# A change to a kernel

A Trainium2 kernel in raw Bass. Each change is traced through the code before it is run; then its result is given, and at the end why.

## The inputs

From the reference program:

~~~python
kernel_name = 'mk_xattn_ffn_d2_seqx_r8_80cbb8'
~~~

The reference program's inputs, by name, type and shape:

~~~text
x: float32 [32, 64, 256]
ctx_2048: float32 [32, 64, 256]
mask_BxS2_ik0: int32 [32, 64]
L0_xattn_Wq: float32 [256, 256]
L0_xattn_Wg: float32 [256, 256]
L0_xattn_bg: float32 [256]
L0_xattn_Wkv: float32 [512, 256]
L0_xattn_Wo: float32 [256, 256]
L0_ffn_gate_w: float32 [8, 256]
L0_ffn_w_gate: float32 [8, 128, 256]
L0_ffn_w_up: float32 [8, 128, 256]
L0_ffn_w_down: float32 [8, 256, 128]
L0_ffn_sh_gate: float32 [256, 256]
L0_ffn_sh_up: float32 [256, 256]
L0_ffn_sh_down: float32 [256, 256]
L0_ffn_se_gate_w: float32 [1, 256]
L1_xattn_Wq: float32 [256, 256]
L1_xattn_bq: float32 [256]
L1_xattn_Wk: float32 [256, 256]
L1_xattn_bk: float32 [256]
L1_xattn_Wv: float32 [256, 256]
L1_xattn_bv: float32 [256]
L1_xattn_Wo: float32 [256, 256]
L1_xattn_bo: float32 [256]
L1_xattn_ln_gamma: float32 [256]
L1_xattn_ln_beta: float32 [256]
L1_xattn_residual_scale: float32 []
L1_ffn_W0: float32 [1024, 256]
L1_ffn_bias0: float32 [1024]
L1_ffn_W1: float32 [256, 1024]
L1_ffn_bias1: float32 [256]
~~~

## The kernel

This version passes the check below. Parts that the changes do not touch are left out, as marked.

~~~python
from contextlib import ExitStack
import numpy as np
import concourse.bass as bass
from concourse import mybir
F32 = mybir.dt.float32
F32R = mybir.dt.float32r
F16 = mybir.dt.float16
I32 = mybir.dt.int32
U32 = mybir.dt.uint32
ALU = mybir.AluOpType
ACT = mybir.ActivationFunctionType
AXIS = mybir.AxisListType
P = 128
BATCHES, SEQ, D = 32, 64, 256
TOKENS = BATCHES * SEQ
TILES = TOKENS // P
PER_TILE = P // SEQ
KC = D // P
HEADS, HD = 16, 16
HPC = P // HD
PAIRS = HEADS // 2
# ... lines 22 to 29 left out
VC = P + HPC
PVC = 2 * HD + 2
# ... lines 32 to 34 left out
GROUPS_SH = TOKENS // 512
# ... lines 36 to 46 stand in the diff
FFN_USED = KC * W1_COLS + (EXPERTS + SH // P) * D
# ... lines 48 to 56 left out
ARENA_F = 6784
B_T, B_Q, B_GO, B_KV, B_A, B_S, B_TA = 0, 1, 2, 3, 4, 5, 7
H_G, H_U, H_O = (3, 6), (5, 1), (4, 2)
E_T, E_GU, E_H, E_Y = 0, (1, 2), 3, (4, 5)
X_T, X_Q, X_K, X_V, X_O, X_C, X_S = 0, 1, 2, 3, 4, 5, 6
M_T, M_H, M_O = 0, 1, 5
class Slot:
    def __init__(self, at, ring, count, pair=None):
        self.at, self.ring, self.count = at, ring, count
        self.pair = at // 2 if isinstance(at, int) else pair
    def tile(self, ahead):
        t = self.at + ahead
        if isinstance(t, int) and not 0 <= t < self.count:
            return None
        return t, (self.ring + ahead) % 2
# ... lines 72 to 76 left out
    def is_at(self, at):
        return isinstance(self.at, int) and self.at == at
def slots(eng, count, first, last, body, low=4):
# ... lines 80 to 87 left out
def each_slot(first, last, body):
    for s in range(first, last + 1):
        body(Slot(s, s % 2, TILES))
def after(eng, sem, t, back=0, base=0, per=1, extra=0):
    if isinstance(t, int) and t - back < 0:
        if base:
            eng.wait_ge(sem, base)
        return
    eng.wait_ge(sem, t * per + (base + per * (1 - back) + extra))
def after_plain(eng, held, sem, t, base=0):
    value = t + (base + 1)
    if not isinstance(t, int):
        value = eng.to_reg(value)
    eng.wait_ge(*held)
    eng.wait_ge(sem, value)
def build(nc, A, out):
    xs_d = nc.dram_tensor("xs_rows", (XROWS, D), F32, kind="Internal").ap()
    ys_d = nc.dram_tensor("ys_rows", (BLOCKS * P, D), F32, kind="Internal").ap()
    with ExitStack() as ctx:
        def sb(name, shape, dt=F32):
            return ctx.enter_context(nc.sbuf_tensor(name, shape, dt))
        def sem(name):
            return ctx.enter_context(nc.semaphore(name))
# ... lines 111 to 119 left out
        af = sb("arena_f", [P, ARENA_F])
        ctx_raw = sb("ctx_raw", [P, 2, D])
        ident = sb("ident", [P, P])
# ... lines 123 to 137 left out
        st = sb("st", [P, 2, 6])
        mv = sb("mv", [P, 2, 2])
        ve = sb("ve", [P, 2])
        rstd = sb("rstd", [P, 2])
        st2 = sb("st2", [P, 2, 6])
# ... lines 143 to 150 stand in the diff
        rw_raw, rwh, rwl = sb("rw_raw", [P, KC, ROUTES]), sb("rwh", [P, KC, ROUTES], F32R), sb("rwl", [P, KC, ROUTES], F32R)
        r_st, r_mv, r_ve = sb("r_st", [P, 2, 6]), sb("r_mv", [P, TILES, 2]), sb("r_ve", [P, TILES])
        r_rstd, r_shift = sb("r_rstd", [P, TILES]), sb("r_shift", [P, TILES])
# ... lines 154 to 160 stand in the diff
        posf, posi = sb("posf", [P, 2, TILES]), sb("posi", [P, 2, TILES], U32)
# ... lines 162 to 168 left out
        PS = ctx.enter_context(nc.psum_tensor("PS", [P, 8, 512], F32))
        def carve(arena, sizes):
            at, parts = 0, []
            for n in sizes:
                parts.append(arena[:, at:at + n])
                at += n
            assert at <= arena.shape[1], at
            return parts
        def ring(ap):
            return ap.rearrange("p (r n) -> p r n", r=2)
        xTh, xTl, aTh, aTl = map(ring, carve(ar, [512] * 4))
# ... lines 180 to 182 left out
        (xn,) = map(ring, carve(af, [512]))
        _, ek, rk, eq, rq, kk, qq, thg, ag, vx, smat, az = carve(af, [512] * 9 + [2 * 2 * VC, 4 * 2 * VC, D])
        ek, rk, kk, thg, ag, vx = map(ring, (ek, rk, kk, thg, ag, vx))
        vx = [vx[:, r, :].rearrange("p (c n) -> p c n", c=2) for r in range(2)]
        smat = smat.rearrange("p (r b n) -> p r b n", r=2, b=2)
# ... lines 188 to 191 left out
        picks = raw[:, 1764:2020].rearrange("p (k t e) -> p k t e", k=2, e=EXPERTS)
# ... lines 193 to 203 stand in the diff
        _, bxh, bxl, bhh, _, bhl = carve(ar, [1024, 1024, 1024, 512, 1024, 512])
        bxh, bxl, bhh, bhl = map(ring, (bxh, bxl, bhh, bhl))
        gy = raw[:, 0:1024].rearrange("p (r k n) -> p r k n", r=2, k=2)
        _, kb, pp, cn, _, vb, dl, dn = map(ring, carve(af, [512, 1024, 2048, 512, 256, 4 * PAIRS * PVC, 512, 512]))
# ... lines 208 to 223 left out
        kvw, qw, gw, ow = (wmat(w0h, w0l, at, KC, n) for at, n in ((L0_KV, 512), (L0_Q, D), (L0_G, D), (L0_O, D)))
# ... lines 225 to 228 left out
        x_in = [sem("x_in_first"), sem("x_in_rest")]
        ident_in, const_in, late_in = sem("ident_in"), sem("const_in"), sem("late_in")
        w0_in = [sem(f"w0_in{i}") for i in range(3)]
        w0_hi, w0_lo = sem("w0_hi"), sem("w0_lo")
        ctx_in = [sem("ctx_in0"), sem("ctx_in1")]
        w_in = [sem("w_in0"), sem("w_in1")]
# ... lines 235 to 241 stand in the diff
        router_in = sem("router_weights_in")
        x_block_in = [sem(f"x_block_in{i}") for i in range(4)]
        y_stored = [sem(f"y_stored{i}") for i in range(2)]
        y_row_in = [sem(f"y_row_in{i}") for i in range(2)]
        rows_scattered, tails_zeroed = [sem(f"rows_scattered{i}") for i in range(8)], sem("tails_zeroed")
        block = ctx.enter_context(nc.Block())
        def product(out_ap, left, right, first=True, last=True):
            (lh, ll), (rh, rl) = left, right
            nc.tensor.matmul(out_ap, lh, rh, start=first, stop=False)
            nc.tensor.matmul(out_ap, lh, rl, start=False, stop=False)
            return nc.tensor.matmul(out_ap, ll, rh, start=False, stop=last)
# ... lines 253 to 279 stand in the diff
            base = LN_BASE[stage]
            after(pe, xn_ready, t, 0, base)
# ... lines 282 to 284 left out
            last.then_inc(xT_psum, 1)
        def xT_hi_step(act, stage, t, r, bank):
            base = LN_BASE[stage]
            after(act, xT_psum, t, 0, base)
            after(act, xT_lo, t, 2, base)
            nc.scalar.activation(xTh[:, :, r * P:(r + 1) * P], PS[:, bank, 0:D].rearrange("p (c t) -> p c t", c=KC),
                                 ACT.Copy).then_inc(xT_hi, 1)
        def xT_lo_step(dve, stage, t, r, bank):
            after(dve, xT_hi, t, 0, LN_BASE[stage])
            at = slice(r * P, (r + 1) * P)
            nc.vector.tensor_tensor(xTl[:, :, at], PS[:, bank, 0:D].rearrange("p (c t) -> p c t", c=KC),
                                    xTh[:, :, at].bitcast(F32), ALU.subtract).then_inc(xT_lo, 1)
# ... lines 297 to 304 left out
        def aT(r, c):
            return [w[:, r, c * P:(c + 1) * P] for w in (aTh, aTl)]
        def in_ring(eng, sems, t, r, before=0):
# ... lines 308 to 351 left out
        S0 = {n: sem("s0_" + n) for n in (
            "kv_psum", "q_psum", "g_psum", "k_exp", "k_relu", "v_ready", "q_exp", "q_relu", "gate_tanh", "k_ready", "q_ready",
            "ktv_psum", "s_ready", "attn_psum", "den", "z", "az", "ag_ready", "agT_psum", "agT_hi", "agT_lo",
            "o_psum")}
        R = {n: sem("route_" + n) for n in (
            "setup", "below", "weights_hi", "weights", "moments", "shift", "xn", "T", "hi", "lo", "psum", "scores", "top",
            "gap", "gap_e", "mix", "member", "carry", "rank_psum", "total_psum", "place", "table", "rows", "words", "tails", "first")}
# ... lines 359 to 453 left out
        def _(pool):
# ... lines 455 to 465 left out
            def route_rstd(u):
                pool.wait_ge(R["moments"], 2 * u + 2)
                nc.gpsimd.tensor_tensor(r_ve[:, u:u + 1], r_mv[:, u, 1:2], eps[:, 0:1], ALU.add).then_inc(R["shift"], 1)
                pool.wait_ge(R["shift"], 3 * u + 1)
                nc.gpsimd.tensor_tensor(r_rstd[:, u:u + 1], r_ve[:, u:u + 1], mhalf[:, 0:1],
                                        ALU.pow).then_inc(R["shift"], 1)
# ... lines 472 to 492 stand in the diff
                for k in range(2):
                    nc.gpsimd.indirect_dma_start(
# ... lines 495 to 506 stand in the diff
                for r in range(2):
# ... lines 508 to 566 left out
        def _(act):
# ... lines 568 to 577 left out
            def route_norm(u):
                act.wait_ge(R["shift"], 3 * u + 3)
                if u >= 8:
                    act.wait_ge(R["T"], u - 7)
                    act.wait_ge(rows_scattered[u % 8], 32)
                nc.scalar.activation(xn2[u % 8], x[:, u, :], ACT.Identity, bias=r_shift[:, u:u + 1],
                                     scale=r_rstd[:, u:u + 1]).then_inc(R["xn"], 1)
            def route_hi(u):
                act.wait_ge(R["T"], u + 1)
                nc.scalar.activation(xT2h[:, :, u * P:(u + 1) * P],
                                     PS[:, B_T, D:2 * D].rearrange("p (c t) -> p c t", c=KC),
                                     ACT.Copy).then_inc(R["hi"], 1)
# ... lines 590 to 596 stand in the diff
                    after(act, S0["k_ready"], t, 2)
                    nc.scalar.activation(ek[:, r, :], PS[:, B_KV, 0:D], ACT.Exp).then_inc(S0["k_exp"], 1)
                    nc.scalar.activation(rk[:, r, :], PS[:, B_KV, 0:D], ACT.Relu).then_inc(S0["k_relu"], 1)
                    after(act, S0["ktv_psum"], t, 2)
# ... lines 601 to 614 stand in the diff
                    after(act, S0["q_ready"], s.pair, 1)
                    nc.scalar.activation(eq, PS[:, B_Q, :], ACT.Exp).then_inc(S0["q_exp"], 1)
                    nc.scalar.activation(rq, PS[:, B_Q, :], ACT.Relu).then_inc(S0["q_relu"], 1)
                if tile := s.tile(0):
                    t, r = tile
                    after(act, S0["g_psum"], t)
# ... lines 621 to 650 stand in the diff
                g, m = divmod(q, 2)
                act.wait_ge(S1["h"], q + 1)
# ... lines 653 to 671 stand in the diff
                act.wait_ge(E["T"], j + 1)
                if j >= 2:
                    act.wait_ge(E["gu"], 2 * (j - 1))
                nc.scalar.activation(bxh[:, j % 2, :], PS[:, E_T, :], ACT.Copy).then_inc(E["x_hi"], 1)
# ... lines 676 to 774 left out
        def _(dve):
# ... lines 776 to 790 left out
            def setup_late():
# ... lines 792 to 799 left out
                dve.wait_ge(R["weights_hi"], 1)
                nc.vector.tensor_tensor(rwl[:, :, :], rw_raw[:, :, :], rwh[:, :, :].bitcast(F32),
                                        ALU.subtract).then_inc(R["weights"], 1)
                dve.wait_ge(R["setup"], 4)
                nc.vector.tensor_scalar(below[:, :], step[:, :], lane[:, 0:1], None, ALU.is_gt).then_inc(R["below"], 1)
                nc.vector.tensor_tensor(upto8[:, :, :], wide(iota8, 2, EXPERTS), wide(iota8, 1, EXPERTS), ALU.is_ge)
# ... lines 806 to 817 stand in the diff
            xT_lo_step(dve, 0, 1, 1, B_T)
            setup()
            split_w0(2, L0_O, L0_COLS)
            def route_stats(u):
                dve.wait_ge(x_done[0], u + 1)
# ... lines 823 to 827 left out
            def route_lo(u):
                at = slice(u * P, (u + 1) * P)
                dve.wait_ge(R["hi"], u + 1)
                nc.vector.tensor_tensor(xT2l[:, :, at], PS[:, B_T, D:2 * D].rearrange("p (c t) -> p c t", c=KC),
                                        xT2h[:, :, at].bitcast(F32), ALU.subtract).then_inc(R["lo"], 1)
            def route_top(u):
                dve.wait_ge(R["scores"], u + 1)
                nc.vector.max(top_v[:, u, :], route_sc[:, u, 0:EXPERTS]).then_inc(R["top"], 1)
                dve.wait_ge(R["top"], 2 * u + 1)
                nc.vector.max_index(top_i[:, u, :], top_v[:, u, :], route_sc[:, u, 0:EXPERTS]).then_inc(R["top"], 1)
# ... lines 838 to 858 left out
            def places(b):
                done, tiles = R["place"], slice(b * PER_BATCH, (b + 1) * PER_BATCH)
                rank = PS[:, B_TA, RANK_AT:RANK_AT + PER_BATCH * EXPERTS].rearrange("p (t e) -> p t e", e=EXPERTS)
                dve.wait_ge(R["rank_psum"], b + 1)
                nc.vector.scalar_tensor_tensor(out=place[:, tiles, :], in0=wide(iota8, 1, PER_BATCH), scalar=float(REGION),
                                               in1=rank, op0=ALU.mult, op1=ALU.add).then_inc(done, 1)
# ... lines 865 to 869 left out
# ... lines 870 to 886 stand in the diff
                    after(dve, S0["k_relu"], t)
                    after(dve, S0["ktv_psum"], t, 2)
# ... lines 889 to 911 stand in the diff
                    after(dve, S0["attn_psum"], s.at, 1)
                    nc.vector.scalar_tensor_tensor(out=qq, in0=eq, scalar=1.0, in1=rq,
                                                   op0=ALU.min, op1=ALU.add).then_inc(S0["q_ready"], 1)
                if tile := s.tile(0):
                    t, r = tile
                    after(dve, S0["ktv_psum"], t)
                    after(dve, S0["attn_psum"], t, 2)
                    for b in range(2):
# ... lines 920 to 948 stand in the diff
                                               in1=PS[:, H_G[q % 2], :], op0=ALU.add, op1=ALU.mult).then_inc(S1["a"], 1)
            def hidden(q):
                dve.wait_ge(S1["a"], q + 1)
                dve.wait_ge(S1["u_psum"], q + 1)
                nc.vector.tensor_tensor(hid[:, q % 3, :], hid[:, q % 3, :], PS[:, H_U[q % 2], :],
                                        ALU.mult).then_inc(S1["h"], 1)
            def hidden_lo(q):
                g, m = divmod(q, 2)
                dve.wait_ge(S1["h_hi"], q + 1)
                nc.vector.tensor_tensor(hTl[:, g % 2, m, :], hid[:, q % 3, :], hTh[:, g % 2, m, :].bitcast(F32),
                                        ALU.subtract).then_inc(S1["h_lo"], 1)
# ... lines 960 to 983 left out
                nc.vector.tensor_copy(tail_i[:, :], tail_f[:, :]).then_inc(R["tails"], 1)
# ... lines 985 to 1020 left out
            def result_places():
# ... lines 1022 to 1029 left out
                dve.wait_ge(R["place"], 4 * TILES // PER_BATCH)
# ... lines 1031 to 1033 left out
                nc.vector.tensor_reduce(posf[:, :, :], picked, AXIS.X,
# ... lines 1035 to 1063 stand in the diff
            add_shared(2)
            hidden(4)
# ... lines 1066 to 1162 left out
                nc.vector.tensor_tensor(sums_place(r, 1), sums, sums_place(r, 0), ALU.add).then_inc(S2["den"], 1)
# ... lines 1164 to 1255 left out
        def _(pe):
            pe.wait_ge(ident_in, 16)
            def route_T(u):
                pe.wait_ge(R["xn"], u + 1)
                if u >= 1:
                    pe.wait_ge(R["lo"], u)
                for c in range(KC):
                    last = nc.tensor.transpose(PS[:, B_T, D + c * P:D + (c + 1) * P], xn2[u % 8][:, c * P:(c + 1) * P],
                                               ident[:, :])
                last.then_inc(R["T"], 1)
# ... lines 1266 to 1272 stand in the diff
                for c in range(KC):
# ... lines 1274 to 1283 stand in the diff
                if b >= 1:
# ... lines 1285 to 1293 left out
            def total_members():
# ... lines 1295 to 1328 stand in the diff
                            last = product(PS[:, B_Q, m * 2 * P:(m + 1) * 2 * P],
# ... lines 1330 to 1332 left out
                if tile := s.tile(0):
                    t, r = tile
# ... lines 1335 to 1348 stand in the diff
                    after(pe, S0["k_ready"], t)
                    after(pe, S0["v_ready"], t)
                    after(pe, S0["s_ready"], t, 1)
                    for b in range(2):
                        for c in range(KC):
                            last = nc.tensor.matmul(PS[:, B_S + b, c * VC:(c + 1) * VC],
# ... lines 1355 to 1397 stand in the diff
                                   [w[:, c, g * 512:(g + 1) * 512] for w in (xT2h, xT2l)], c == 0, c == KC - 1)
                last.then_inc(S1[n], 1)
            def shared_out(t):
                g, at = t // 4, slice(t % 4 * P, (t % 4 + 1) * P)
# ... lines 1402 to 1427 stand in the diff
                        shared_in(2 * g + 2, part) if 2 * g + 2 < 2 * GROUPS_SH else None
# ... lines 1429 to 1676 left out
~~~

## The check

Each version is built for the chip and then run in the instruction-level simulator with its race detector on. The run must end, and the outputs must be finite and agree with the reference within bounds. A version can fail by a data race, a semaphore race, a deadlock, NaN or inf, wrong values, a read of memory that it has not written, or a refusal by the build. The simulator fills memory that was never written with NaN and refuses most reads of bytes that still belong to an earlier tile. The race detector takes semaphore waits and drains, with what follows from them, as order. Queue order serves between TensorE's matmuls and transposes, except in the row-tile case below; on another engine it does not order a compute instruction's write after an earlier compute instruction's read, whatever the distance. It also counts as data races, when nothing orders them, two engines on one PSUM bank and 32-partition quadrant, reads included; two matmuls from different row tiles of one tiling mode into one bank and quadrant; and two Pool instructions in which different Q7 cores both read or both write the same 16 partitions, the cores being counted from each operand's start partition. A wait on an engine's compute instruction covers its earlier compute instructions. Most reads of SBUF or PSUM bytes last written under another tensor's name are refused, padding included.

## Change 1, to the kernel above

~~~diff
--- before.py
+++ after.py
@@ -36,11 +36,13 @@
 RANK_AT, TOTAL_AT = 272, 304
 LOAD = 4
 PER_BATCH = 4
+SCATTER_AFTER = 10
 DOWN_MAX = (EXPERTS - 1) * D
 XROWS = EXPERTS * REGION + TAIL * P
 ROUTES = EXPERTS + 2
 ROUTER_AT = 2 * EXPERTS * EH + 2 * SH
 LN_BASE = (0, None, TILES, 2 * TILES)
+MOMENTS_BASE = (None, None, 0, TILES)
 L0_KV, L0_Q, L0_G, L0_O = 0, 2 * 512, 2 * 512 + 2 * D, 2 * 512 + 4 * D
 L0_COLS = L0_O + 2 * D
 W1_COLS = 2 * EXPERTS * EH + 2 * SH + EXPERTS + 2
@@ -143,8 +145,8 @@
         mv2 = sb("mv2", [P, 2, 2])
         ve2 = sb("ve2", [P, 2])
         rstd2 = sb("rstd2", [P, 2])
-        mhalf = sb("mhalf", [P, 1])
-        eps = sb("eps", [P, 1])
+        mhalf = sb("mhalf", [P, 2])
+        eps = sb("eps", [P, 2])
         tiny = sb("tiny", [P, 2, 80])
         top_i = sb("top_i", [P, TILES, 8], U32)
         top_f = sb("top_f", [P, 2, TILES])
@@ -154,7 +156,8 @@
         lane, step_i, step = sb("lane", [P, 1]), sb("step_i", [P, P], I32), sb("step", [P, P])
         below, ones = sb("below", [P, P]), sb("ones", [P, P])
         carry, carry_all = sb("carry", [P, EXPERTS]), sb("carry_all", [P, EXPERTS])
-        shift = sb("shift", [P, 2])
+        a_mv, a_ve = sb("a_mv", [P, TILES, 2]), sb("a_ve", [P, TILES])
+        a_rstd, a_shift = sb("a_rstd", [P, TILES]), sb("a_shift", [P, TILES])
         upto8 = sb("upto8", [P, EXPERTS, EXPERTS])
         gaps, gap_e = sb("gaps", [P, 2, TILES]), sb("gap_e", [P, 2, TILES])
         mix_d, mix, mix2 = sb("mix_d", [P, 2, TILES]), sb("mix", [P, 2, TILES]), sb("mix2", [P, TILES])
@@ -193,11 +196,11 @@
         member = raw[:, 2020:2148].rearrange("p (t e) -> p t e", e=EXPERTS)
         place = raw[:, 2148:2276].rearrange("p (t e) -> p t e", e=EXPERTS)
         picked = raw[:, 2276:2532].rearrange("p (k t e) -> p k t e", k=2, e=EXPERTS)
-        hid, cmp, zeros = carve(af, [4096, 3 * 512, 896, D])[1:]
+        _, hid, _, cmp, zeros = carve(af, [512, 3 * 512, 3584, 896, D])
         hid = hid.rearrange("p (r n) -> p r n", r=3)
         cmp = cmp[:, 0:2 * BLOCKS * EXPERTS].rearrange("p (r b e) -> p r b e", r=2, e=EXPERTS)
         hTh, hTl = (w[:, 0:2048].rearrange("p (r m n) -> p r m n", r=2, m=2) for w in (w0h, w0l))
-        _, xb, gub = carve(af, [1536, 2048, 512])
+        _, gub, _, xb = carve(af, [512, 512, 1024, 2048])
         xb = xb.rearrange("p (r b n) -> p r b n", r=4, b=2)
         gub = gub.rearrange("p (r b n) -> p r b n", r=2, b=2)
         yb = ring(raw[:, 1024:2048])
@@ -235,7 +238,7 @@
         setup_v, setup_p = sem("setup_vector"), sem("setup_pool")
         w_hi, w_lo = sem("weights_hi"), sem("weights_lo")
         ln_stats, ln_aggr, ln_var, ln_rstd = sem("ln_stats"), sem("ln_aggr"), sem("ln_var"), sem("ln_rstd")
-        ln_shift = sem("ln_shift")
+        a_moments, a_shifted = sem("a_moments"), sem("a_shifted")
         xn_ready, xT_psum, xT_hi, xT_lo = sem("xn_ready"), sem("xT_psum"), sem("xT_hi"), sem("xT_lo")
         ctx_hi, ctx_lo = sem("ctx_hi"), sem("ctx_lo")
         x_done = [sem(f"x_done{i}") for i in range(3)]
@@ -253,27 +256,25 @@
         def at_tile(t):
             return t % TILES if isinstance(t, int) else t
         def ln_stats_step(dve, stage, t, r):
-            base = LN_BASE[stage]
-            after(dve, ln_var, t, 2, base)
-            after(dve, xn_ready, t, 2, base)
+            after(dve, ln_var, t, 2, MOMENTS_BASE[stage])
+            after(dve, xn_ready, t, 2, LN_BASE[stage])
             if isinstance(t, int) and t >= TILES:
                 dve.wait_ge(x_done[stage], t - TILES + 1)
             nc.vector.bn_stats(st[:, r, :], x[:, at_tile(t), :]).then_inc(ln_stats, 1)
         def ln_aggr_step(dve, stage, t, r):
-            after_plain(dve, (x_in[0], 16), ln_stats, t, LN_BASE[stage])
+            after_plain(dve, (x_in[0], 16), ln_stats, t, MOMENTS_BASE[stage])
             nc.vector.bn_aggr(mv[:, r, :], st[:, r, :]).then_inc(ln_aggr, 1)
         def ln_rstd_step(pool, stage, t, r):
-            base = LN_BASE[stage]
+            base = MOMENTS_BASE[stage]
             after(pool, ln_aggr, t, 0, base)
             nc.gpsimd.tensor_tensor(ve[:, r:r + 1], mv[:, r, 1:2], eps[:, 0:1], ALU.add).then_inc(ln_var, 1)
             after(pool, ln_var, t, 0, base)
-            after(pool, xn_ready, t, 2, base)
+            after(pool, xn_ready, t, 2, LN_BASE[stage])
             nc.gpsimd.tensor_tensor(rstd[:, r:r + 1], ve[:, r:r + 1], mhalf[:, 0:1], ALU.pow).then_inc(ln_rstd, 1)
         def ln_norm_step(dve, stage, t, r, dst):
-            base = LN_BASE[stage]
-            after(dve, ln_rstd, t, 0, base)
-            after(dve, ln_aggr, t, 0, base)
-            after(dve, xT_psum, t, 2, base)
+            after(dve, ln_rstd, t, 0, MOMENTS_BASE[stage])
+            after(dve, ln_aggr, t, 0, MOMENTS_BASE[stage])
+            after(dve, xT_psum, t, 2, LN_BASE[stage])
             nc.vector.tensor_scalar(dst[:, r, :], x[:, at_tile(t), :], mv[:, r, 0:1], rstd[:, r:r + 1],
                                     ALU.subtract, ALU.mult).then_inc(xn_ready, 1)
         def transpose_x(pe, stage, t, r, bank):
@@ -472,21 +473,29 @@
                 pool.wait_ge(R["shift"], 3 * u + 2)
                 nc.gpsimd.tensor_scalar(r_shift[:, u:u + 1], r_mv[:, u, 0:1], r_rstd[:, u:u + 1], -1.0,
                                         ALU.mult, ALU.mult).then_inc(R["shift"], 1)
+            def pair_rstd(p):
+                tiles = slice(2 * p, 2 * p + 2)
+                pool.wait_ge(a_moments, 4 * p + 4)
+                nc.gpsimd.tensor_tensor(a_ve[:, tiles], a_mv[:, tiles, 1], eps[:, :], ALU.add).then_inc(a_shifted, 1)
+                pool.wait_ge(a_shifted, 4 * p + 1)
+                nc.gpsimd.tensor_tensor(a_rstd[:, tiles], a_ve[:, tiles], mhalf[:, :], ALU.pow).then_inc(a_shifted, 1)
+                pool.wait_ge(a_shifted, 4 * p + 2)
+                for t in range(2 * p, 2 * p + 2):
+                    nc.gpsimd.tensor_scalar(a_shift[:, t:t + 1], a_mv[:, t, 0:1], a_rstd[:, t:t + 1], -1.0,
+                                            ALU.mult, ALU.mult).then_inc(a_shifted, 1)
             def slot0(s):
+                if s.is_at(0):
+                    pair_rstd(1)
                 if tile := s.tile(-3):
                     route_rstd(tile[0])
                 if tile := s.tile(2):
-                    t, r = tile
-                    ln_rstd_step(pool, 0, t, r)
-                    pool.wait_ge(ln_rstd, t + 1)
-                    nc.gpsimd.tensor_scalar(shift[:, r:r + 1], mv[:, r, 0:1], rstd[:, r:r + 1], -1.0, ALU.mult,
-                                            ALU.mult).then_inc(ln_shift, 1)
-                if tile := s.tile(2):
                     ctx_lo_step(pool, 0, *tile, S0["kv_psum"])
+                if tile := s.tile(-SCATTER_AFTER):
+                    scatter(tile[0])
                 if tile := s.tile(0):
                     weights_lo_step(pool, 0, *tile)
-                if tile := s.tile(-2 * PER_BATCH):
-                    scatter(tile[0])
+                if s.ring == 1 and s.tile(4):
+                    pair_rstd((s.at + 3) // 2)
             def scatter(t):
                 pool.wait_ge(R["place"], 4 * (t // PER_BATCH + 1))
                 pool.wait_ge(R["xn"], t + 1)
@@ -495,12 +504,11 @@
                         out=xs_d, out_offset=bass.IndirectOffsetOnAxis(posi[:, k, t:t + 1], 0), in_=xn2[t % 8],
                         in_offset=None).then_inc(rows_scattered[t % 8], 16)
             pool.wait_ge(setup_p, 5)
-            for t in range(2):
-                ln_rstd_step(pool, 0, t, t)
+            pair_rstd(0)
             for t in range(2):
                 ctx_lo_step(pool, 0, t, t, S0["kv_psum"])
-            each_slot(0, TILES + PER_BATCH, slot0)
-            for t in range(TILES - PER_BATCH + 1, TILES):
+            each_slot(0, TILES + 2, slot0)
+            for t in range(TILES + 3 - SCATTER_AFTER, TILES):
                 scatter(t)
             def values_setup():
                 pool.wait_ge(S1["h_lo"], 2 * GROUPS_SH)
@@ -590,7 +598,27 @@
             def route_scores(u):
                 act.wait_ge(R["psum"], u + 1)
                 nc.scalar.activation(route_sc[:, u, :], PS[:, B_TA, D:D + ROUTES], ACT.Copy).then_inc(R["scores"], 1)
+            def norm(t):
+                act.wait_ge(a_shifted, 4 * (t // 2) + 4)
+                act.wait_ge(xT_psum, t - 1)
+                nc.scalar.activation(xn[:, t % 2, :], x[:, t, :], ACT.Identity, bias=a_shift[:, t:t + 1],
+                                     scale=a_rstd[:, t:t + 1]).then_inc(xn_ready, 1)
+            def attended_hi(t):
+                act.wait_ge(S0["agT_psum"], t + 1)
+                if t >= 2:
+                    act.wait_ge(S0["o_psum"], t - 1)
+                    act.wait_ge(S0["agT_lo"], t - 1)
+                nc.scalar.activation(aTh[:, t % 2, :], PS[:, B_TA, 0:D], ACT.Copy).then_inc(S0["agT_hi"], 1)
             def slot0(s):
+                if s.at >= 1 and (tile := s.tile(1)):
+                    if s.at >= 5:
+                        act.wait_ge(R["T"], s.at - 4)
+                    after(act, S0["g_psum"], tile[0], 2)
+                    xT_hi_step(act, 0, *tile, B_T)
+                if tile := s.tile(-5):
+                    route_hi(tile[0])
+                if tile := s.tile(-2):
+                    attended_hi(tile[0])
                 if tile := s.tile(0):
                     t, r = tile
                     after(act, S0["kv_psum"], t)
@@ -601,14 +629,11 @@
                     act.wait_ge(setup_p, 5)
                     nc.scalar.activation(vx[r][:, :, 0:P], PS[:, B_KV, D:2 * D].rearrange("p (c n) -> p c n", c=2),
                                          ACT.Copy).then_inc(S0["v_ready"], 1)
-                if tile := s.tile(-3):
-                    route_norm(tile[0])
+                if s.is_at(1):
+                    act.wait_ge(router_in, 16 * KC)
+                    nc.scalar.activation(rwh[:, :, :], rw_raw[:, :, :], ACT.Copy).then_inc(R["weights_hi"], 1)
                 if tile := s.tile(2):
-                    t, r = tile
-                    act.wait_ge(ln_shift, t - 1)
-                    act.wait_ge(xT_psum, t - 1)
-                    nc.scalar.activation(xn[:, r, :], x[:, t, :], ACT.Identity, bias=shift[:, r:r + 1],
-                                         scale=rstd[:, r:r + 1]).then_inc(xn_ready, 1)
+                    norm(tile[0])
                     ctx_hi_step(act, 0, *tile, S0["kv_psum"])
                 if s.ring == 0 and s.tile(0):
                     after(act, S0["q_psum"], s.pair)
@@ -621,30 +646,19 @@
                     after(act, S0["ag_ready"], t, 2)
                     nc.scalar.activation(thg[:, r, :], PS[:, B_GO, 0:D], ACT.Tanh,
                                          scale=0.5).then_inc(S0["gate_tanh"], 1)
-                if tile := s.tile(-4):
+                if tile := s.tile(-5):
                     route_scores(tile[0])
-                if tile := s.tile(2):
-                    after(act, S0["g_psum"], tile[0], 2)
-                    if s.at >= 3:
-                        act.wait_ge(R["T"], s.at - 2)
-                    xT_hi_step(act, 0, *tile, B_T)
                 if tile := s.tile(-3):
-                    route_hi(tile[0])
+                    route_norm(tile[0])
                 if tile := s.tile(0):
                     weights_hi_step(act, 0, *tile)
-                if s.is_at(1):
-                    act.wait_ge(router_in, 16 * KC)
-                    nc.scalar.activation(rwh[:, :, :], rw_raw[:, :, :], ACT.Copy).then_inc(R["weights_hi"], 1)
-                if tile := s.tile(-1):
-                    t, r = tile
-                    after(act, S0["agT_psum"], t)
-                    after(act, S0["o_psum"], t, 2)
-                    after(act, S0["agT_lo"], t, 2)
-                    nc.scalar.activation(aTh[:, r, :], PS[:, B_TA, 0:D], ACT.Copy).then_inc(S0["agT_hi"], 1)
-            each_slot(0, TILES + 1, slot0)
+            each_slot(0, TILES - 1, slot0)
             def shared_tanh(q):
                 act.wait_ge(S1["g_psum"], q + 1)
-                if q >= 3:
+                if q < 3:
+                    act.wait_ge(S0["k_ready"], TILES)
+                    act.wait_ge(S0["q_ready"], TILES // 2)
+                else:
                     act.wait_ge(S1["h_lo"], q - 2)
                 nc.scalar.activation(hid[:, q % 3, :], PS[:, H_G[q % 2], :], ACT.Tanh, scale=0.5).then_inc(S1["tanh"], 1)
             def shared_hi(q):
@@ -653,19 +667,32 @@
                 if g >= 2:
                     act.wait_ge(S1["o_psum"], 4 * (g - 1))
                 nc.scalar.activation(hTh[:, g % 2, m, :], hid[:, q % 3, :], ACT.Copy).then_inc(S1["h_hi"], 1)
+            route_hi(TILES - 5)
+            attended_hi(TILES - 2)
+            route_norm(TILES - 3)
             shared_tanh(0)
+            route_scores(TILES - 5)
+            attended_hi(TILES - 1)
+            route_hi(TILES - 4)
+            route_norm(TILES - 2)
+            route_scores(TILES - 4)
+            shared_hi(0)
+            shared_tanh(1)
+            route_hi(TILES - 3)
             route_norm(TILES - 1)
-            route_hi(TILES - 1)
-            shared_hi(0)
-            route_scores(TILES - 2)
-            shared_tanh(1)
-            route_scores(TILES - 1)
+            route_scores(TILES - 3)
             shared_hi(1)
             shared_tanh(2)
+            route_hi(TILES - 2)
+            route_hi(TILES - 1)
+            route_scores(TILES - 2)
+            route_scores(TILES - 1)
+            shared_hi(2)
+            shared_tanh(3)
             act.wait_ge(R["gap"], 2)
             nc.scalar.activation(gap_e[:, :, :], gaps[:, :, :], ACT.Exp).then_inc(R["gap_e"], 1)
-            shared_hi(2)
-            for q in range(3, 2 * GROUPS_SH):
+            shared_hi(3)
+            for q in range(4, 2 * GROUPS_SH):
                 shared_tanh(q)
                 shared_hi(q)
             def block_x_hi(j):
@@ -806,12 +833,19 @@
                 dve.wait_ge(setup_v, 5)
                 nc.vector.tensor_scalar(rows[:, 1, :], rows[:, 1, :], rs[:, 0:1], None, ALU.mult)
                 nc.vector.tensor_scalar(lim[:, :], lim[:, :], -50.0, None, ALU.add).then_inc(setup_v, 1)
+            def moments(t):
+                if t >= 2:
+                    dve.wait_ge(a_moments, 2 * t - 2)
+                nc.vector.bn_stats(st[:, t % 2, :], x[:, t, :]).then_inc(a_moments, 1)
+                dve.wait_ge(a_moments, 2 * t + 1)
+                nc.vector.bn_aggr(a_mv[:, t, :], st[:, t % 2, :]).then_inc(a_moments, 1)
             dve.wait_ge(x_in[0], 16)
             for t in range(2):
-                ln_stats_step(dve, 0, t, t)
-                ln_aggr_step(dve, 0, t, t)
+                moments(t)
             for t in range(2):
-                ln_norm_step(dve, 0, t, t, xn)
+                dve.wait_ge(a_shifted, 2)
+                nc.vector.tensor_scalar(xn[:, t, :], x[:, t, :], a_mv[:, t, 0:1], a_rstd[:, t:t + 1],
+                                        ALU.subtract, ALU.mult).then_inc(xn_ready, 1)
             split_w0(0, L0_KV, L0_Q)
             xT_lo_step(dve, 0, 0, 0, B_T)
             split_w0(1, L0_Q, L0_O)
@@ -870,17 +904,47 @@
                 nc.vector.tensor_reduce(posf[:, :, tiles], picked[:, :, tiles, :], AXIS.X, ALU.add).then_inc(done, 1)
                 dve.wait_ge(done, 4 * b + 3)
                 nc.vector.tensor_copy(posi[:, :, tiles], posf[:, :, tiles]).then_inc(done, 1)
+            def attended(t):
+                r = t % 2
+                at = PS[:, B_A, 0:2 * VC].rearrange("p (c n) -> p c n", c=2)
+                den, hz = (tiny[:, r, a:a + HEADS].rearrange("p (c h) -> p c h", c=2) for a in (0, HEADS))
+                dve.wait_ge(S0["attn_psum"], t + 1)
+                nc.vector.tensor_scalar(den, at[:, :, P:VC], 1e-6, 2.0, ALU.add, ALU.mult).then_inc(S0["den"], 1)
+                dve.wait_ge(S0["den"], t + 1)
+                nc.vector.reciprocal(hz, den).then_inc(S0["z"], 1)
+                dve.wait_ge(S0["z"], t + 1)
+                nc.vector.tensor_tensor(
+                    az.rearrange("p (c h e) -> p c h e", c=2, h=HPC),
+                    at[:, :, 0:P].rearrange("p c (h e) -> p c h e", h=HPC),
+                    hz.unsqueeze(3).to_broadcast([P, 2, HPC, HD]), ALU.mult).then_inc(S0["az"], 1)
+                dve.wait_ge(S0["az"], t + 1)
+                dve.wait_ge(S0["gate_tanh"], t + 1)
+                if t >= 2:
+                    dve.wait_ge(S0["agT_psum"], t - 1)
+                nc.vector.scalar_tensor_tensor(out=ag[:, r, :], in0=thg[:, r, :], scalar=1.0, in1=az,
+                                               op0=ALU.add, op1=ALU.mult).then_inc(S0["ag_ready"], 1)
+            def add_attended(t):
+                dve.wait_ge(S0["o_psum"], t + 1)
+                nc.vector.tensor_tensor(x[:, t, :], PS[:, B_GO, D:2 * D], x[:, t, :], ALU.add).then_inc(x_done[0], 1)
+            def attended_lo(t):
+                dve.wait_ge(S0["agT_hi"], t + 1)
+                if t >= 2:
+                    dve.wait_ge(S0["o_psum"], t - 1)
+                nc.vector.tensor_tensor(aTl[:, t % 2, :], PS[:, B_TA, 0:D], aTh[:, t % 2, :].bitcast(F32),
+                                        ALU.subtract).then_inc(S0["agT_lo"], 1)
             def slot0(s):
-                if tile := s.tile(-3):
-                    route_stats(tile[0])
-                if s.at >= 2 * PER_BATCH and s.at % PER_BATCH == 0:
-                    choose(s.at // PER_BATCH - 2)
-                if tile := s.tile(2):
-                    t, r = tile
-                    if s.is_at(0):
-                        dve.wait_ge(x_in[1], 16)
-                    ln_stats_step(dve, 0, t, r)
-                    ln_aggr_step(dve, 0, t, r)
+                if s.is_at(0):
+                    dve.wait_ge(x_in[1], 16)
+                    for t in range(2, 4):
+                        moments(t)
+                if s.at >= 1 and (tile := s.tile(1)):
+                    if s.at >= 5:
+                        dve.wait_ge(R["hi"], s.at - 4)
+                    xT_lo_step(dve, 0, *tile, B_T)
+                if tile := s.tile(-5):
+                    route_lo(tile[0])
+                if tile := s.tile(-2):
+                    attended_lo(tile[0])
                 if tile := s.tile(0):
                     t, r = tile
                     after(dve, S0["k_exp"], t)
@@ -889,23 +953,7 @@
                     nc.vector.scalar_tensor_tensor(out=kk[:, r, :], in0=ek[:, r, :], scalar=1.0, in1=rk[:, r, :],
                                                    op0=ALU.min, op1=ALU.add).then_inc(S0["k_ready"], 1)
                 if tile := s.tile(-1):
-                    t, r = tile
-                    at = PS[:, B_A, 0:2 * VC].rearrange("p (c n) -> p c n", c=2)
-                    den, hz = (tiny[:, r, a:a + HEADS].rearrange("p (c h) -> p c h", c=2) for a in (0, HEADS))
-                    after(dve, S0["attn_psum"], t)
-                    nc.vector.tensor_scalar(den, at[:, :, P:VC], 1e-6, 2.0, ALU.add, ALU.mult).then_inc(S0["den"], 1)
-                    after(dve, S0["den"], t)
-                    nc.vector.reciprocal(hz, den).then_inc(S0["z"], 1)
-                    after(dve, S0["z"], t)
-                    nc.vector.tensor_tensor(
-                        az.rearrange("p (c h e) -> p c h e", c=2, h=HPC),
-                        at[:, :, 0:P].rearrange("p c (h e) -> p c h e", h=HPC),
-                        hz.unsqueeze(3).to_broadcast([P, 2, HPC, HD]), ALU.mult).then_inc(S0["az"], 1)
-                    after(dve, S0["az"], t)
-                    after(dve, S0["gate_tanh"], t)
-                    after(dve, S0["agT_psum"], t, 2)
-                    nc.vector.scalar_tensor_tensor(out=ag[:, r, :], in0=thg[:, r, :], scalar=1.0, in1=az,
-                                                   op0=ALU.add, op1=ALU.mult).then_inc(S0["ag_ready"], 1)
+                    attended(tile[0])
                 if s.ring == 0 and s.tile(0):
                     after(dve, S0["q_exp"], s.pair)
                     after(dve, S0["q_relu"], s.pair)
@@ -920,29 +968,20 @@
                         last = nc.vector.tensor_tensor(smat[:, r, b, :], PS[:, B_S + b, 0:2 * VC], blockmask[:, :],
                                                        ALU.mult)
                     last.then_inc(S0["s_ready"], 1)
-                if s.at >= 2 * PER_BATCH and s.at % PER_BATCH == 0:
+                if s.at % PER_BATCH == 1 and s.tile(-2 * PER_BATCH - 1):
                     places(s.at // PER_BATCH - 2)
                 if tile := s.tile(-2):
-                    t, r = tile
-                    after(dve, S0["o_psum"], t)
-                    nc.vector.tensor_tensor(x[:, t, :], PS[:, B_GO, D:2 * D], x[:, t, :], ALU.add).then_inc(x_done[0], 1)
-                if tile := s.tile(2):
-                    if s.at >= 3:
-                        dve.wait_ge(R["hi"], s.at - 2)
-                    xT_lo_step(dve, 0, *tile, B_T)
-                if tile := s.tile(-3):
-                    route_lo(tile[0])
-                if tile := s.tile(-1):
-                    t, r = tile
-                    after(dve, S0["agT_hi"], t)
-                    after(dve, S0["o_psum"], t, 2)
-                    nc.vector.tensor_tensor(aTl[:, r, :], PS[:, B_TA, 0:D], aTh[:, r, :].bitcast(F32),
-                                            ALU.subtract).then_inc(S0["agT_lo"], 1)
-                if tile := s.tile(-4):
+                    add_attended(tile[0])
+                    route_stats(tile[0])
+                if tile := s.tile(4):
+                    moments(tile[0])
+                if tile := s.tile(-5):
                     route_top(tile[0])
+                if s.at % PER_BATCH == 0 and s.tile(-2 * PER_BATCH):
+                    choose(s.at // PER_BATCH - 2)
                 if s.is_at(2):
                     setup_late()
-            each_slot(0, TILES + 1, slot0)
+            each_slot(0, TILES - 1, slot0)
             def gate_factor(q):
                 dve.wait_ge(S1["tanh"], q + 1)
                 nc.vector.scalar_tensor_tensor(out=hid[:, q % 3, :], in0=hid[:, q % 3, :], scalar=1.0,
@@ -1035,29 +1074,45 @@
                                         ALU.add).then_inc(done, 1)
                 dve.wait_ge(done, 5)
                 nc.vector.tensor_copy(posy[:, :, :], posf[:, :, :]).then_inc(done, 1)
+            last_batch = TILES // PER_BATCH - 1
+            route_lo(TILES - 5)
+            attended_lo(TILES - 2)
+            attended(TILES - 1)
+            add_attended(TILES - 2)
+            route_stats(TILES - 2)
+            gate_factor(0)
+            route_top(TILES - 5)
+            choose(last_batch - 1)
+            attended_lo(TILES - 1)
+            route_lo(TILES - 4)
+            hidden(0)
+            add_attended(TILES - 1)
             route_stats(TILES - 1)
-            gate_factor(0)
-            hidden(0)
-            route_lo(TILES - 1)
             hidden_lo(0)
-            route_top(TILES - 2)
+            route_top(TILES - 4)
             gate_factor(1)
             hidden(1)
-            route_top(TILES - 1)
-            choose(TILES // PER_BATCH - 1)
-            carry_over(TILES // PER_BATCH)
+            route_lo(TILES - 3)
+            hidden_lo(1)
+            places(last_batch - 1)
+            route_top(TILES - 3)
+            gate_factor(2)
+            hidden(2)
+            route_lo(TILES - 2)
+            route_lo(TILES - 1)
+            hidden_lo(2)
+            for t in range(TILES - 2, TILES):
+                route_top(t)
+            choose(last_batch)
+            carry_over(last_batch + 1)
             gap_step()
-            hidden_lo(1)
-            gate_factor(2)
-            dve.wait_ge(R["total_psum"], 1)
-            places(TILES // PER_BATCH - 1)
-            tails()
-            hidden(2)
-            hidden_lo(2)
-            mixing()
             gate_factor(3)
             hidden(3)
+            dve.wait_ge(R["total_psum"], 1)
+            places(last_batch)
+            tails()
             hidden_lo(3)
+            mixing()
             for t in range(2):
                 add_shared(t)
             gate_factor(4)
@@ -1266,7 +1321,7 @@
             def route(u):
                 at = slice(u * P, (u + 1) * P)
                 pe.wait_ge(R["lo"], u + 1)
-                pe.wait_ge(S0["agT_lo"], min(u + 3, TILES))
+                pe.wait_ge(S0["agT_lo"], min(u + 4, TILES))
                 pe.wait_ge(R["weights"], 1)
                 if u >= 1:
                     pe.wait_ge(R["scores"], u)
@@ -1274,10 +1329,10 @@
                     last = product(PS[:, B_TA, D:D + ROUTES], [w[:, c, at] for w in (xT2h, xT2l)],
                                    [w[:, c, :] for w in (rwh, rwl)], c == 0, c == KC - 1)
                 last.then_inc(R["psum"], 1)
-            def rank_members(b):
+            def rank_members(b, scored):
                 tiles = slice(b * PER_BATCH, (b + 1) * PER_BATCH)
                 pe.wait_ge(R["member"], 3 * b + 3)
-                pe.wait_ge(R["scores"], min(4 * b + 5, TILES))
+                pe.wait_ge(R["scores"], scored)
                 pe.wait_ge(R["setup"], 4)
                 rank = PS[:, B_TA, RANK_AT:RANK_AT + PER_BATCH * EXPERTS].rearrange("p (t e) -> p t e", e=EXPERTS)
                 nc.tensor.matmul(rank, below[:, :], member[:, tiles, :], start=True, stop=False)
@@ -1295,34 +1350,53 @@
                 pe.wait_ge(R["carry"], TILES // PER_BATCH)
                 nc.tensor.matmul(PS[:, B_TA, TOTAL_AT:TOTAL_AT + EXPERTS], ones[:, :], carry_all[:, :], start=True,
                                  stop=True).then_inc(R["total_psum"], 1)
+            def attention(t):
+                pair, r = t // 2, t % 2
+                pe.wait_ge(S0["q_ready"], pair + 1)
+                pe.wait_ge(S0["s_ready"], t + 1)
+                if t >= 1:
+                    pe.wait_ge(S0["az"], t)
+                for b in range(2):
+                    for c in range(KC):
+                        at = c * 2 * P + r * P + SEQ * b
+                        last = nc.tensor.matmul(PS[SEQ * b:SEQ * (b + 1), B_A, c * VC:(c + 1) * VC],
+                                                qq[:, at:at + SEQ], smat[:, r, b, c * VC:(c + 1) * VC],
+                                                start=True, stop=True)
+                last.then_inc(S0["attn_psum"], 1)
+            def attended_out(t):
+                pe.wait_ge(S0["agT_lo"], t + 1)
+                pe.wait_ge(S0["gate_tanh"], min(t + 3, TILES))
+                if t >= 1:
+                    pe.wait_ge(x_done[0], t)
+                for c in range(KC):
+                    last = product(PS[:, B_GO, D:2 * D], aT(t % 2, c), [w[:, c, :] for w in ow], c == 0, c == KC - 1)
+                last.then_inc(S0["o_psum"], 1)
+            def attended_T(t):
+                pe.wait_ge(S0["ag_ready"], t + 1)
+                if t >= 1:
+                    pe.wait_ge(S0["agT_lo"], t)
+                for c in range(KC):
+                    last = nc.tensor.transpose(PS[:, B_TA, c * P:(c + 1) * P], ag[:, t % 2, c * P:(c + 1) * P],
+                                               ident[:, :])
+                last.then_inc(S0["agT_psum"], 1)
             def slot0(s):
                 if tile := s.tile(0):
                     t, r = tile
                     after(pe, ctx_lo, t)
                     after(pe, ctx_hi, t)
-                    if isinstance(t, int) and t == 0:
+                    if s.is_at(0):
                         pe.wait_ge(w0_lo, 1)
                     after(pe, S0["v_ready"], t, 1)
                     for c in range(KC):
                         last = product(PS[:, B_KV, :], cT(r, c), [w[:, c, :] for w in kvw], c == 0, c == KC - 1)
                     last.then_inc(S0["kv_psum"], 1)
                 if tile := s.tile(-1):
-                    t, r = tile
-                    after(pe, S0["q_ready"], (s.pair, s.pair - 1)[s.ring == 0])
-                    after(pe, S0["s_ready"], t)
-                    after(pe, S0["az"], t, 1)
-                    for b in range(2):
-                        for c in range(KC):
-                            at = c * 2 * P + r * P + SEQ * b
-                            last = nc.tensor.matmul(PS[SEQ * b:SEQ * (b + 1), B_A, c * VC:(c + 1) * VC],
-                                                    qq[:, at:at + SEQ], smat[:, r, b, c * VC:(c + 1) * VC],
-                                                    start=True, stop=True)
-                    last.then_inc(S0["attn_psum"], 1)
+                    attention(tile[0])
                 if s.ring == 0 and s.tile(0):
                     after(pe, xT_lo, s.at, -1)
                     after(pe, S0["q_exp"], s.pair, 1)
                     after(pe, S0["q_relu"], s.pair, 1)
-                    if isinstance(s.at, int) and s.at == 0:
+                    if s.is_at(0):
                         pe.wait_ge(w0_lo, 2)
                     for m in range(KC):
                         for c in range(KC):
@@ -1335,14 +1409,14 @@
                     after(pe, xT_lo, t)
                     after(pe, S0["gate_tanh"], t, 1)
                     after(pe, x_done[0], t, 3)
-                    if isinstance(t, int) and t == 0:
+                    if s.is_at(0):
                         pe.wait_ge(setup_v, 2)
                     for c in range(KC):
                         product(PS[:, B_GO, 0:D], xT(r, c), [w[:, c, :] for w in gw], c == 0, False)
                     nc.tensor.matmul(PS[:, B_GO, 0:D], one_row[:, :], bgh[:, :], start=False, stop=False)
                     nc.tensor.matmul(PS[:, B_GO, 0:D], one_row[:, :], bgl[:, :], start=False,
                                      stop=True).then_inc(S0["g_psum"], 1)
-                if tile := s.tile(-4):
+                if tile := s.tile(-5):
                     route(tile[0])
                 if tile := s.tile(0):
                     t, r = tile
@@ -1355,43 +1429,34 @@
                                                     kk[SEQ * b:SEQ * (b + 1), r, c * P:(c + 1) * P],
                                                     vx[r][SEQ * b:SEQ * (b + 1), c, :], start=True, stop=True)
                     last.then_inc(S0["ktv_psum"], 1)
-                if s.at >= 2 * PER_BATCH and s.at % PER_BATCH == 0:
-                    rank_members(s.at // PER_BATCH - 2)
-                if tile := s.tile(-2):
-                    t, r = tile
-                    after(pe, S0["agT_lo"], t)
-                    if here := s.tile(0):
-                        after(pe, S0["gate_tanh"], here[0])
-                    after(pe, x_done[0], t, 1)
-                    for c in range(KC):
-                        last = product(PS[:, B_GO, D:2 * D], aT(r, c), [w[:, c, :] for w in ow], c == 0, c == KC - 1)
-                    last.then_inc(S0["o_psum"], 1)
+                if s.at % PER_BATCH == 1 and s.tile(-2 * PER_BATCH - 1):
+                    rank_members(s.at // PER_BATCH - 2, s.at - 4)
                 if tile := s.tile(2):
-                    if s.at >= 4:
-                        pe.wait_ge(R["lo"], s.at - 3)
+                    if s.at >= 5:
+                        pe.wait_ge(R["lo"], s.at - 4)
                     transpose_x(pe, 0, *tile, B_T)
-                if tile := s.tile(-3):
+                if tile := s.tile(-4):
                     if s.at + 2 >= TILES:
                         pe.wait_ge(xT_lo, TILES)
                     route_T(tile[0])
+                if tile := s.tile(-2):
+                    attended_out(tile[0])
                 if tile := s.tile(-1):
-                    t, r = tile
-                    if s.at >= 4:
-                        pe.wait_ge(R["scores"], s.at - 3)
-                    if s.at >= 2 * PER_BATCH and s.at % PER_BATCH == 0:
+                    if s.at >= 5:
+                        pe.wait_ge(R["scores"], s.at - 4)
+                    if s.at % PER_BATCH == 1 and s.tile(-2 * PER_BATCH - 1):
                         pe.wait_ge(R["place"], 4 * (s.at // PER_BATCH - 2) + 1)
-                    after(pe, S0["ag_ready"], t)
-                    after(pe, S0["agT_lo"], t, 1)
-                    for c in range(KC):
-                        last = nc.tensor.transpose(PS[:, B_TA, c * P:(c + 1) * P], ag[:, r, c * P:(c + 1) * P],
-                                                   ident[:, :])
-                    last.then_inc(S0["agT_psum"], 1)
-            each_slot(-2, TILES + 1, slot0)
+                    attended_T(tile[0])
+            each_slot(-2, TILES - 1, slot0)
             def shared_in(q, part):
                 g, m = divmod(q, 2)
                 bank, n = ((H_G, "g_psum"), (H_U, "u_psum"))[part]
                 if q >= 2:
                     pe.wait_ge(S1["h"], q - 1)
+                else:
+                    pe.wait_ge(S0["v_ready"], TILES)
+                    pe.wait_ge(S0["s_ready"], TILES)
+                    pe.wait_ge(S0["q_relu"], TILES // 2)
                 at = 2 * EXPERTS * EH + part * SH + m * P
                 for c in range(KC):
                     last = product(PS[:, bank[q % 2], :], [w[c][:, at:at + P] for w in (wfh, wfl)],
@@ -1402,26 +1467,40 @@
                 pe.wait_ge(S1["h_lo"], 2 * (g + 1))
                 if t >= 2:
                     pe.wait_ge(x_shared, t - 1)
+                else:
+                    pe.wait_ge(S0["az"], TILES)
+                    pe.wait_ge(x_done[0], TILES)
                 for m in range(2):
                     last = product(PS[:, H_O[t % 2], 0:D], [w[:, g % 2, m, at] for w in (hTh, hTl)],
                                    [w[:, (EXPERTS + m) * D:(EXPERTS + m + 1) * D] for w in downs], m == 0, m == 1)
                 last.then_inc(S1["o_psum"], 1)
             pe.wait_ge(w_lo, TILES)
-            pe.wait_ge(S0["v_ready"], TILES)
-            pe.wait_ge(x_done[0], TILES)
-            for part in range(2):
-                shared_in(0, part)
+            shared_in(0, 0)
+            attention(TILES - 1)
+            route(TILES - 5)
+            shared_in(0, 1)
+            route_T(TILES - 4)
+            attended_out(TILES - 2)
+            pe.wait_ge(R["scores"], TILES - 4)
+            attended_T(TILES - 1)
+            shared_in(1, 0)
+            route(TILES - 4)
+            attended_out(TILES - 1)
+            route_T(TILES - 3)
+            shared_in(1, 1)
+            shared_in(2, 0)
+            route(TILES - 3)
+            route_T(TILES - 2)
+            rank_members(TILES // PER_BATCH - 2, TILES - 2)
+            shared_in(2, 1)
+            pe.wait_ge(R["place"], 4 * (TILES // PER_BATCH - 2) + 1)
             route_T(TILES - 1)
             route(TILES - 2)
-            for part in range(2):
-                shared_in(1, part)
             route(TILES - 1)
             for part in range(2):
-                shared_in(2, part)
-            rank_members(TILES // PER_BATCH - 1)
+                shared_in(3, part)
+            rank_members(TILES // PER_BATCH - 1, TILES)
             total_members()
-            for part in range(2):
-                shared_in(3, part)
             for g in range(1, GROUPS_SH + 1):
                 if g < GROUPS_SH:
                     for part in range(2):
~~~

### Trace

1. Hunks in order.
 - Constants: `SCATTER_AFTER = 10`, `MOMENTS_BASE`.
 - `mhalf`, `eps` widen to [P,2]; `shift` gives way to `a_mv, a_ve, a_rstd, a_shift`.
 - Arena carve: `hid` moves to arena_f 512..2047, `cmp` stays at 5632..6527, `zeros` at 6528..6783; `gub` moves to 512..1023, `xb` to 2048..4095.
 - Semaphores: `ln_shift` out, `a_moments`, `a_shifted` in.
 - LN step helpers use `MOMENTS_BASE` for moment semaphores.
 - Pool: `pair_rstd`, scatter 10 slots late.
 - ACT: reordered slots, `norm`, `attended_hi`, a hand-written tail.
 - DVE: `moments`, `attended`, `attended_lo`, `add_attended`, tail.
 - PE: route moves to -5, route_T to -4, tail interleaved with shared_in; new bank waits.

2. Arena sizes. 512+1536+3584+896+256 = 6784 = ARENA_F, so `zeros` ends exactly at the limit. `gub`/`xb`: 512+512+1024+2048 = 4096. Stage-0 carve: xn 0..511, ek 512..1023, rk 1024..1535, eq 1536..2047, rq 2048..2559, kk 2560..3071, qq 3072..3583, thg 3584..4095, ag 4096..4607, then vx 2*2*VC = 544 to 5151, smat 1088 to 6239, az 6240..6495. `hid` therefore covers exactly ek, rk, eq.

3. Does `hid` overwrite live ek/rk/eq? The writer is ACT in `shared_tanh(q<3)`, which waits `S0["k_ready"] >= TILES` and `q_ready >= TILES // 2`. The DVE reads of ek, rk end with k_ready 16, of eq with q_ready 8. ACT's own writes to them precede, and the DVE read waited k_exp/k_relu, so order follows. That closes it.

4. `cmp` at 5632..6527 overlaps smat (5152..6239) and az (6240..6495); `zeros` lies above 6496. cmp is written by DVE in late lines after `tails()`, left out. Its readers of smat are PE `attention(15)`, and DVE itself waits attn_psum 16 in `attended(15)`; az is read by DVE in its ag instruction, whose ag_ready 16 is implied by agT_hi 16 waited in `attended_lo(15)`. Both precede `tails()`. In `zeros`, 6528..6783 is beyond az's end 6495, so no stage-0 tensor shares it. Closed.

5. Moments counts. `moments(t)` increments a_moments twice: stats gives 2t+1, aggr 2t+2. The stats of t waits 2t-2, the aggr of t-2, so st[t%2] is free. `pair_rstd(p)` waits 4p+4, which is both aggr of 2p+1. Increments of a_shifted: 4 per pair, waits 4p+1, 4p+2. Tile norms wait 4*(t//2)+4. DVE's first two norms wait a_shifted>=2: a_rstd written at increment 2. Does DVE read a_mv ordered? Pool's wait on a_moments 4 precedes a_shifted 1, so it follows. All increments of each semaphore come from one engine.

6. Who runs which pair? Pool: pair_rstd(0) before, pair 1 at slot 0 first, then in odd slots s with tile(4): s=1 gives p=2, s=11 gives p=7 (s.at+4=15). Pairs 0..7 all covered. DVE produces moments 2,3 at slot 0, then t = s+4, up to 15 at s=11. Pair 2 needs moments 4,5: slot 0 and slot 1 ends. At slot 0, ACT `norm(2)` needs a_shifted 8, pair 1, needing moments 2,3 at DVE slot 0's start. Closed. Slot 2's norm(4) needs pair 2 at the end of Pool slot 1, needing moments(5) at DVE slot 1; slot 1 of DVE needs kv etc. of tile 1 only. Closed.

7. MOMENTS_BASE for stages 2, 3: stage 0 no longer increments ln_stats, ln_aggr, ln_var, ln_rstd; base 0 for stage 2, 16 for 3. xn_ready still gets 16 in stage 0 (DVE 2, ACT 14), so LN_BASE 16 holds. In `after(dve, ln_var, t, 2, 0)` at t<2 with base 0 there is no wait: st was last used by DVE's aggr of tiles 14, 15. Is stats of stage 2 ordered after that? a_shifted 32 leads ACT norm(15), xn_ready 16; the wait `after(dve, xn_ready, t, 2, 16)` gives wait 16. It also depends on a_moments 32 through Pool. Closed. mv, rstd, ve are fresh in stage 2.

8. Pool operand shapes: `a_mv[:, tiles, 1]` is [P,2] with step 2, `eps[:, :]` [P,2], matching. eps and mhalf fills are unprinted `memset` lines; if they address `[:, :]`, both columns are written. `eps[:, 0:1]` in printed users does not show the fill; the deciding line is left out.

9. xT at slot s. PE transposes tile s+2 to B_T[0:D] in slot s; ACT and DVE take tile s+1 at slot s start for s>=1. Slots -2, -1 give tiles 0, 1. Tile 2 is transposed in slot 0, taken in slot 1. The lo of tile 1 is done by DVE before. PE `transpose_x` left-out lines presumably wait xT_lo; bank B_T is also used by route_T(s-4) columns D..2D. PE slot s: transpose x (s+2) waits R["lo"] s-4 (route_T of s-5 finished), then route_T(s-4) after. At ACT slot s: waits R["T"] >= s-4, i.e. route_T(s-5) of PE slot s-1 done, then xT_hi of tile s+1. ACT then route_hi(s-5). DVE slot s: waits R["hi"] s-4, then xT_lo(s+1), then route_lo(s-5). Does ACT's xT_hi read collide with DVE's route_lo(s-6) read? That is ordered: transpose_x(s+1) in slot s-1 waits R["lo"] s-5, which covers route_lo(s-6), and ACT's xT_hi waits xT_psum. Does DVE collide with ACT's route_hi(s-5)? R["hi"]>=s-4 covers it. PE's route_T(s-4) in slot s follows transpose_x(s+2), which waits lo. Closed for s from 5; for s=14, no transpose, and the PE waits xT_lo 16 and R["lo"] via route_T's own u=10 waiting lo>=10. In slot 14 route_T(10) needs route_lo(9), done in DVE slot 14. ACT slot 14 does xT_hi(15), then route_hi(9). Closed.

10. B_TA (bank 7): attended_T(s-1) at cols 0..D, route at D.., ranks at 272+. PE slot s: route(s-5) waits agT_lo >= min(s-1,16), covering attended_lo(s-2). attended_T(s-1) waits scores s-4, covering route s-5. Rank in slots 9, 13: rank_members(b, s-4) waits scores s-4, then attended_T waits place. Rank 272..303 versus D+ROUTES = 256+10 = 266: disjoint. ACT route_scores(s-5) follows PE's route, after agT_lo(s-2): no DVE read concurrent. Slot 9's places(0) needs rank from PE slot 9, which needs choose(0) at DVE slot 8 end, requiring route_top(3) at slot 8. Slot 13: choose(1) at slot 12, top(7) at slot 12. Closed. DVE slot 9 does places before route_top(4), and route_scores(4) is ACT slot 9 with no DVE wait in front. No cycle.

11. B_GO: gate in slot s is read by ACT tanh(s); attended_out(s-2) waits gate_tanh(s+1), x_done s-2; next gate waits x_done by tile s-3+1 = s-2, with `after(..., t, 3)`. attended_out(s-3)'s bank read by DVE add_attended(s-3) covered: x_done >= s-2. But attended_out(s-2) of slot s and gate of s+1: x_done >= s-1. Closed, including ACT's tanh.

12. xn2 ring of 8 against scatter. route_norm(u>=8) waits rows_scattered[u%8] >= 32. Scatter(t) runs in slot t+10, before weights_lo. route_norm(8) runs at ACT slot 11, scatter(0) at Pool slot 10, needing place 4 at DVE slot 9. route_norm(12), slot 15, needs scatter(4) at Pool slot 14, needing place 8 from places(1), DVE slot 13. route_norm(13) in the tail needs scatter(5), slot 15. Loop is 0..18: scatter up to t=8, then range 9..15. route_norm(15) needs scatter(7) in slot 17: place 8. Scatter(8) needs places(2) in DVE's tail, after hidden(1), hidden_lo(1); the Pool work needed for those precedes scatter(8) on Pool. Is the R["shift"] for route_norm(13) from Pool slot 16, after scatter(5)? Yes, no cycle.

13. Tail cycles. PE: shared_in(0,0), attention(15), route(11) needs lo 12 (route_lo(11)... `R["lo"] >= u+1 = 12`).  PE route_T(11) was slot 15 (u=s-4=11); ACT tail route_hi(11), DVE route_lo(11). Fine. route also waits agT_lo min(15,16)=15: attended_lo(14), DVE tail second, ACT attended_hi(14) needs agT_psum 15, slot 15. Then shared_in(0,1), route_T(12) needs xn 13 (slot 15). attended_out(14); scores 12, ACT route_scores(11) after shared_tanh(0), which needs g_psum 1. DVE `gate_factor(0)` comes after route_stats(14), which needs attended_out(14): no loop. attended_T(15) needs ag_ready 16 from attended(15), earlier. ACT attended_hi(15), DVE attended_lo(15) follow choose(2), which waits top 12 from route_top(11). PE shared_in(1,0), route(12) needs agT_lo 16. Then hidden(0) needs u_psum 1. ACT route_norm(14) needs route_stats(14), done. ACT shared_hi(0) needs hidden(0). ACT route_norm(15) needs add_attended(15), from attended_out(15) before route_T(13). All match.

14. Bank use by shared_in: H_G (3,6), H_U (5,1); q<2 waits v_ready 16 (bank 3), s_ready (5, 6), q_relu 8 (bank 1), but bank 5, 6 are B_S+0, B_S+1. q_relu covers q_exp on ACT. k reads in bank 3 are ACT's, earlier than v_ready. H_O = (4,2): bank 4 B_A, az; bank 2 x_done. Does g_psum read of bank 6 by ACT tanh collide? No other user. Closed.

15. Tail B_T: route_T(13) waits lo 13, route_lo(12). route_T(14), (15) similarly; DVE does route_lo(14), then route_lo(15), after places(2). PE route_T(15) waits place 4*2+1 = 9, places(2) on DVE precedes. rank_members(2, 14) waits scores 14 = route_scores(13), and ACT has it before shared_hi(1). PE route(13) precedes. shared_in(2,1) after rank needs h>=1. PE route(14) after place 9: bank 7 free; route(15) waits scores 15: ACT route_hi(15) precedes route_scores(14) and needs only T 16. rank(3, 16) after shared_in(3): h>=2. Shared_tanh(3) on ACT needs h_lo 1. DVE gap_step before gate_factor(3) needs gap_e later in mixing only. carry_over/choose(3) need no PE work after `route(15)`. Closed.

16. `xb`, `gub` in arena: gub 512..1023 is hid slot 0; xb 2048..4095 avoids hid. rq, kk, qq, thg lie under xb, last read by PE/DVE in stage 0; xb's loads wait on left-out lines, though block loads need scattered rows, whose chain passes through x_done and places(3). hid slot 0's last reads are h_lo; `values_setup` waits `h_lo` 8 but gub's writer lines are left out, so that line stays open; previously gub lay at 3584..4095 beside hid too.

17. Step 16's last clause is corrected: old hid began at 4096 and old gub ended at 4095, so the two did not overlap. gub is now on hid slot 0. Its writer must follow DVE's hidden_lo(6) read (q%3=0). That writer needs E-stage matmuls over gathered rows, and PE's shared_out(g=3) waits `S1["h_lo"] >= 8` before the expert stage in program order. So any gub write waiting on expert PSUM is ordered behind h_lo 8. Closed.

18. Weighing. No printed line gives a cycle or an unordered access. The riskiest new access is `hid` over ek/rk/eq, closed by `act.wait_ge(S0["k_ready"], TILES)` and its q_ready neighbour; next is gub over hid slot 0, closed through shared_out's h_lo wait. Left-out memset and load lines keep some doubt. The forecast is a pass.

Verdict before the run: it passes the check (chance of passing: 77 in 100).

### Result

The version passed the check. It also gave the right result on a Trainium2 chip.

## Why change 1 passed

A near version failed with a data race:

~~~text
RaceCondition: Single-core race (core 0)
WRITE(arena_f) without proper synchronization with prior op WRITE(arena_f) which is Pool instruction #161, but this WRITE is only synchronized with Pool instructions through #144.
Prior Instruction I-1328 :  PL Memset wait:S[s1_h_lo]>=8 out=[dt.float32@arena_f_set+4352:[[6784, 128], [1, 544]]] mode=Const constant=0  update:S[setup_pool]++1
Current Instruction I-2509 : ACT Activation wait:S[e_gu]>=4 out=[dt.float32@arena_f_set+4352:[[6784, 128], [1, 256]]] in=[dt.float32@PS_set+1024:[[4096, 128], [256, 2], [1, 128]], 0, 0.5, 0] func=ActivationFunctionType.Tanh  update:S[e_tanh]++1
~~~

From that version to this one:

~~~diff
--- before.py
+++ after.py
@@ -201,5 +201,5 @@
         cmp = cmp[:, 0:2 * BLOCKS * EXPERTS].rearrange("p (r b e) -> p r b e", r=2, e=EXPERTS)
         hTh, hTl = (w[:, 0:2048].rearrange("p (r m n) -> p r m n", r=2, m=2) for w in (w0h, w0l))
-        _, xb, gub = carve(af, [2048, 2048, 512])
+        _, gub, _, xb = carve(af, [512, 512, 1024, 2048])
         xb = xb.rearrange("p (r b n) -> p r b n", r=4, b=2)
         gub = gub.rearrange("p (r b n) -> p r b n", r=2, b=2)
~~~

The arena carve could most easily have broken it. `values_setup` on Pool, after `pool.wait_ge(S1["h_lo"], 2 * GROUPS_SH)`, clears a 544-column range starting at 4352. The carve `[512, 1024, 2048, 512, 256, 4 * PAIRS * PVC, 512, 512]` puts `vb` there, at 4352..5439.

The near version's `carve(af, [2048, 2048, 512])` placed `gub` at 4096..4607, so its second ring half, 4352..4607, lay on `vb`. The message names that pair: Pool memset I-1328 and the ACT Tanh I-2509, both writing from 4352. ACT, with its wait on `e_gu`, was synchronized with Pool through #144 only, while the memset is #161. Two writes from two engines had no order.

The passing line `_, gub, _, xb = carve(af, [512, 512, 1024, 2048])` puts `gub` at 512..1023 and `xb` at 2048..4095, both clear of `vb`. `gub` then shares columns with `hid` slot 0. That slot's last read is in `hidden_lo(6)`, and `shared_out` for g = 3 waits `h_lo` >= 8; the chain from there to `gub`'s writer runs through left-out lines.

The deciding rule, that different engines' writes to the same bytes need semaphore order, comes from the check and the message.

The trace in hindsight. Steps 3, 16 and 17 decided it. Never compared: `gub` and `xb` against `vb` at 4352..5439, the pair that broke the near version, `gub` against `kb` at 512..1535, and `xb` against `pp` and `cn` at 1536..4095.

Step 6 is false in "needs kv etc. of tile 1 only": DVE slot 1 also runs `xT_lo_step` for tile 2 and `attended(0)`. Step 14 is false in "No other user": `gate_factor` on DVE also reads `H_G`, ordered by its wait on `tanh`. Step 10 is false in "no DVE wait in front": before `route_scores(4)`, ACT slot 9 waits for `k_ready` and `ag_ready` of tile 7, which come from DVE slots 7 and 8, so there is still no cycle. Step 13 is false where it has ACT's `attended_hi(15)` follow `choose(2)`: it waits for PE's `attended_T(15)`, which needs `attended(15)`, earlier on DVE than `choose(2)`. Its "top 12" is a tile count, since `route_top` counts two per tile and leaves 24 after tile 11.

Steps 4, 8, 9, 13, 15, 16 and 17 rest partly on left-out lines (`choose`, the memsets, `transpose_x`, `carry_over`, the expert stage). The pass settles for the simulator the doubts over the `eps` and `mhalf` fills and `gub` on `hid`.

To carry over. When a buffer moves inside a shared arena, compare its new columns with every carve of that arena, later stages' early memsets included, and find the wait or drain that orders each overlapping pair of accesses by different engines of which at least one is a write.
